# A change to a kernel

A Trainium2 kernel in raw Bass. Each change is traced through the code before it is run; then its result is given, and at the end why.

## The inputs

The reference program's inputs, by name, type and shape:

~~~text
x: float32 [32, 100, 256]
ctx_1024: float32 [32, 361, 256]
L0_xattn_Wq: float32 [256, 256]
L0_xattn_bq: float32 [256]
L0_xattn_Wkv: float32 [256, 512]
L0_xattn_bkv: float32 [512]
L0_ffn_centroids: float32 [8, 256]
L0_ffn_ln_g: float32 [8, 256]
L0_ffn_ln_b: float32 [8, 256]
L0_ffn_w1: float32 [8, 1024, 256]
L0_ffn_b1: float32 [8, 1024]
L0_ffn_w2: float32 [8, 256, 1024]
L0_ffn_b2: float32 [8, 256]
L1_xattn_Wq: float32 [256, 256]
L1_xattn_bq: float32 [256]
L1_xattn_Wk: float32 [256, 256]
L1_xattn_bk: float32 [256]
L1_xattn_Wv: float32 [256, 256]
L1_xattn_bv: float32 [256]
L1_xattn_Wo: float32 [256, 256]
L1_xattn_bo: float32 [256]
L1_xattn_g0: float32 [256]
L1_xattn_b0: float32 [256]
L1_xattn_g1: float32 [256]
L1_xattn_b1: float32 [256]
L1_ffn_Wg: float32 [8, 256]
L1_ffn_W1: float32 [8, 1024, 256]
L1_ffn_b1: float32 [8, 1024]
L1_ffn_Wo: float32 [256, 512]
L1_ffn_bo: float32 [256]
~~~

## The kernel

This version passes the check below. Parts that the changes do not touch are left out, as marked.

~~~python
from contextlib import ExitStack
import concourse.bass as bass
from concourse import mybir
ALU = mybir.AluOpType
ACT = mybir.ActivationFunctionType
F32 = mybir.dt.float32
BF16 = mybir.dt.bfloat16
F32R = mybir.dt.float32r
I32 = mybir.dt.int32
AX_X = mybir.AxisListType.X
NB, LQ, LK, D = 32, 100, 361, 256
DC = D // 128
LKP = LK + LK % 2
KTILES = [(0, 121), (121, 120), (241, 120)]
E = 8
F = 1024
FC = F // 128
GH = F // 2
TOK = NB * LQ
FLAT = TOK // 128
# ... lines 21 to 24 left out
NT1 = slot_tiles(2 * TOK)
NTMAX = 64
EARLY, LISTED = 4, 1
KEPT = {"before": [LQ, LQ], "ones": [128, 128], "run": [128, E, NB], "pref": [LQ, E], "tile_no": [128, NTMAX],
# ... lines 29 to 31 left out
        self.r, self.p, self.low = r, p, low
# ... lines 33 to 55 left out
def stage_semaphore(nc, sems, name):
    sems.append(nc.alloc_semaphore(name=name))
# ... lines 58 to 63 left out
        self.engine, self.sem, self.base, self.n = engine, sem, 0, 0
# ... lines 65 to 72 left out
def attention(nc, layer, t, env):
# ... lines 74 to 76 left out
    PER = DC * HT
# ... lines 78 to 80 left out
    NP = H // 2
# ... lines 82 to 89 left out
    def place(pos):
        r, t = pos // PER, pos % PER
        return slice(ROWS * r, ROWS * r + ROWS), t // HT, t % HT
    def head_at(pos):
        rows, chunk, m = place(pos)
# ... lines 95 to 97 left out
    with ExitStack() as ctx:
        def sb(name, shape, dt=F32):
            return ctx.enter_context(nc.sbuf_tensor(tag + name, shape, dt))
        def sem(name):
            return stage_semaphore(nc, sems, tag + name)
# ... lines 103 to 106 left out
        ident = sb("ident", [128, 128])
# ... lines 108 to 149 left out
        keep = sb("keep", [LQ, D])
        rows = sb("rows", [128, DC, E])
        if layer == 1:
# ... lines 153 to 159 left out
            gidx = [sb(f"gidx{p}", [LQ, 1], I32) for p in range(2)]
# ... lines 161 to 223 left out
        dve_turns = sem("dve_turns")
        pool_turns = env["pool_turns"]
# ... lines 226 to 234 left out
        gidx_ready = sem("gidx_ready")
        first = [(bq, t["bq"]), (bk, t["bk"]), (ident, t["ident"]), (wq, t["wq"])]
# ... lines 237 to 249 left out
        def _(sp):
# ... lines 251 to 257 left out
            def store(b):
                sp.wait_ge(keep_ready, b.count(1, 1))
                sp.dma_start(t["keep"][bass.ds(b.at * LQ, LQ), :], keep[:]).then_inc(keep_stored, 16)
                if layer == 1:
                    sp.wait_ge(x3_ready, b.count(1, 1))
                    sp.dma_start(t["x_rows"][bass.ds(b.at * LQ, LQ), :],
                                 X[0:LQ, bass.ds(b.at, 1), :].rearrange("q o d -> q (o d)")).then_inc(x_stored, 16)
# ... lines 265 to 299 left out
        def _(pe):
# ... lines 301 to 354 left out
            def score_rows(b, j):
# ... lines 356 to 361 left out
                for half in range(2):
                    rows, chunk, m = place(half * NP + j)
# ... lines 364 to 372 left out
            def scores(b, s):
# ... lines 374 to 382 left out
                for r in range(GROUPS):
                    rows = place(PER * r)[0]
                    nc.tensor.matmul(ST[0:n, r, 0:PER * LQ], ones_bf[rows, 0:n], MXM[rows, :, :, :],
                                     start=True, stop=False)
                for k, (K, Q) in enumerate(((KT[b.p], QM[b.p]), (KT[b.p], QL), (KL[b.p], QM[b.p]))):
                    for t in range(0, PER, HT):
                        for r in range(GROUPS):
                            rows, chunk, _ = place(PER * r + t)
# ... lines 391 to 439 left out
            def step(b, fr, ahead, back, tail):
                nxt, nxt2, prev = b.plus(1), b.plus(2), b.plus(-1)
                def rows_of(*pairs):
# ... lines 443 to 643 left out
        def _(pool):
# ... lines 645 to 694 left out
                nc.gpsimd.tensor_copy(gidx[b.p][:], env["slots"][:, bass.ds(b.at, 1)]).then_inc(gidx_ready, 1)
            def gather(b):
                pool.wait_ge(gidx_ready, b.count(1, 1))
                wait_apart()
                nc.gpsimd.indirect_dma_start(yg[b.p][:], None, t["ys"], bass.IndirectOffsetOnAxis(gidx[b.p][:], 0)
                                             ).then_inc(yg_loaded[b.p], 16)
# ... lines 701 to 735 left out
            def residual1(b):
                row = X[0:LQ, bass.ds(b.at, 1), :].rearrange("q o d -> q (o d)")
                pool.wait_ge(o3_ready, b.count(1, 1))
                nc.gpsimd.tensor_tensor(row, row, o3[:], ALU.add).then_inc(x3_ready, 1)
# ... lines 740 to 808 left out
        def _(dve):
            V_ = nc.vector
            link = Links(dve, dve_own[0])
            def wait_apart():
                dve.sem_inc(dve_turns, 1)
# ... lines 814 to 819 left out
            def variance(k, b):
# ... lines 821 to 825 left out
                V_.tensor_scalar(ve[k][:], mv[k][:, 1:2], LN_EPS, None, ALU.add).then_inc(var_ready[k], 1)
# ... lines 827 to 830 left out
            def input_stats(b):
                if layer == 1:
                    dve.wait_ge(yg_loaded[b.p], b.r * 16 + 16)
                    V_.scalar_tensor_tensor(xrow(b), yg[b.p][:], env["alpha"][:, bass.ds(b.at, 1)], xrow(b),
                                            ALU.mult, ALU.add).then_inc(x2_done, 1)
                    dve.wait_ge(x2_done, b.count(1, 1))
                norm_stats(0, b, xrow(b))
            def masked_queries(b):
                if b.low >= 2:
                    dve.wait_ge(st_ps, b.count(NS, -NS))
                for h in range(DC):
                    dve.wait_ge(qf_ready, b.count(DC, h + 1))
                    V_.tensor_tensor(
                        QM[b.p][:, h], qf[:, h, :].unsqueeze(1).to_broadcast([128, HT, LQ]),
                        mask[:].unsqueeze(2).to_broadcast([128, HT, LQ]), ALU.mult).then_inc(qm_ready, 1)
# ... lines 846 to 860 left out
            def normalise(b):
# ... lines 862 to 866 left out
                V_.tensor_tensor(o[:].rearrange("q (h d) -> q h d", h=H), mm[:, :, 0:HD],
                                 rs[:].unsqueeze(2).to_broadcast([LQ, H, HD]), ALU.mult).then_inc(norm_read, 1)
# ... lines 869 to 881 left out
            def shifted(out, k, shift):
                return V_.scalar_tensor_tensor(out, out, rstd[k][:], shift, ALU.mult, ALU.add)
# ... lines 884 to 887 left out
            def tail1c(b):
                rstd_of(1, b)
                shifted(o1[:], 1, b0b[:]).then_inc(o1_ready, 1)
# ... lines 891 to 906 left out
            def end1(b, part):
                if part == 0:
                    rstd_of(2, b)
                    shifted(o3[:], 2, b1b[:]).then_inc(o3_ready, 1)
# ... lines 911 to 985 left out
        link.sem, link.base, link.n = own[1], (i - LOOP_FROM // 2) * per, 0
# ... lines 987 to 989 left out
    link.sem, link.base, link.n = own[2], 0, 0
# ... lines 991 to 993 left out
def routing(nc, layer, t, env):
    NT = (NT0, NT1)[layer]
# ... lines 996 to 998 left out
    with ExitStack() as ctx:
        def sb(name, shape, dt=F32):
            return ctx.enter_context(nc.sbuf_tensor(tag + name, shape, dt))
        def sem(name):
            return stage_semaphore(nc, sems, tag + name)
        before, ones, run, pref, tile_no, tok_no, ident = (env["kept"][n] for n in KEPT)
# ... lines 1005 to 1018 left out
        val = [sb(f"val{k}", [LQ, NB]) for k in range(2)]
        den = sb("den", [LQ, NB])
# ... lines 1021 to 1024 left out
        seqs = sb("seqs", [LQ, 2, NB], BF16)
        in_row = [sb("in_row0", [LQ, 128, NB], BF16)]
        in_tile = [sb("in_tile0", [LQ, 3, NT, NB], BF16)]
        if layer == 0:
            rows_of = sb("rows_of", [LQ, 128, NB], BF16)
            tiles_of = sb("tiles_of", [LQ, NT, NB], BF16)
        else:
            spare = env["high"][0:LQ, EARLY:E].rearrange("q e c f -> q (e c f)").bitcast(BF16)
            ends = [0, 128 * NB, 128 * NB + NT * NB, 2 * 128 * NB + NT * NB, 2 * 128 * NB + 4 * NT * NB]
            rows_of, tiles_of, row1, tile1 = (spare[:, a:z] for a, z in zip(ends, ends[1:]))
            rows_of, row1 = (v.rearrange("q (r b) -> q r b", b=NB) for v in (rows_of, row1))
            tiles_of = tiles_of.rearrange("q (j b) -> q j b", b=NB)
            in_row.append(row1)
            in_tile.append(tile1.rearrange("q (a j b) -> q a j b", a=3, b=NB))
        tok_f = sb("tok_f", [128, NT])
# ... lines 1040 to 1047 stand in the diff
        flat_ps = sem("flat_ps")
        by_seq_ready = sem("by_seq_ready")
        by_seq_stored = sem("by_seq_stored")
# ... lines 1051 to 1053 left out
        act_done = sem("act_done")
        mask_ready = sem("mask_ready")
        counted = sem("counted")
# ... lines 1057 to 1063 stand in the diff
        def _(sp):
            for dst, src in consts:
                sp.dma_start(dst[:], src).then_inc(loaded, 16)
# ... lines 1067 to 1070 left out
            if layer == 1:
                sp.wait_ge(by_seq_ready, 1)
                sp.dma_start(t["lists"].rearrange("k b q -> b k q"), by_seq[:]).then_inc(by_seq_stored, 16)
                sp.wait_ge(by_seq_stored, 16)
                sp.dma_start(env["flat"][:], t["lists"].rearrange("k b q -> k (b q)").rearrange(
                    "k (p i) -> p k i", i=FLAT)).then_inc(flat_loaded, 16)
                sp.wait_ge(flat_loaded, 16)
        @block.scalar
        def _(act):
            act.wait_ge(act_ready, 1)
            if layer == 0:
                nc.scalar.activation(env["alpha"][:], top[:], ACT.Sigmoid).then_inc(act_done, 1)
            else:
                nc.scalar.activation(pr[:], w[:], ACT.Exp).then_inc(act_done, 1)
# ... lines 1085 to 1091 stand in the diff
            pe.wait_ge(mask_ready, 1)
            nc.tensor.matmul(PS[0:LQ, 0, 0:BE], before[:], MM[:].rearrange("q b e -> q (b e)"),
                             start=True, stop=True)
            nc.tensor.matmul(PS[:, 1, 0:BE], ones[0:LQ, :], MM[:].rearrange("q b e -> q (b e)"),
                             start=True, stop=True).then_inc(counted, 1)
# ... lines 1097 to 1104 stand in the diff
                for b in range(NB):
                    if b == NB // 2:
                        pe.wait_ge(slots_ready, 2 * k + 2)
                    last = nc.tensor.matmul(PS[:, 2, 0:2 * NT], in_row[k][:, :, b],
# ... lines 1109 to 1112 left out
        def _(dve):
# ... lines 1114 to 1124 left out
                link(V_.tensor_copy(env["tile_e"][:], fl[:]))
# ... lines 1126 to 1135 left out
            else:
# ... lines 1137 to 1146 left out
                link(V_.tensor_copy(val[1][:], top[:]))
                link(V_.tensor_tensor(MM[:], M[0][:], M[1][:], ALU.add))
                V_.tensor_tensor(den[:], val[0][:], val[1][:], ALU.add).then_inc(mask_ready, 1)
                dve.wait_ge(mask_ready, 1)
# ... lines 1151 to 1157 stand in the diff
            link(V_.tensor_tensor_scan(upto[:].rearrange("p e b -> p (e b)"), run[:].rearrange("p e b -> p (e b)"),
                                       tot[:].rearrange("p e b -> p (e b)"), 0.0, ALU.mult, ALU.add))
            link(V_.tensor_scalar(count[:], upto[:, :, NB - 1], 127.0, None, ALU.add))
# ... lines 1161 to 1165 left out
            link(V_.tensor_tensor(pos[:], PS[0:LQ, 0, 0:BE].rearrange("q (b e) -> q b e", e=E),
                                  upto[0:LQ].rearrange("q e b -> q b e"), ALU.add))
            link(V_.tensor_tensor(pos[:], pos[:], over_b(tbase, LQ), ALU.add))
            for k in range(layer + 1):
# ... lines 1170 to 1178 stand in the diff
                link(V_.tensor_copy(row_b[:], row_i[:]))
                if k == 0:
                    dve.wait_ge(loaded, 16 * len(consts))
                for half in range(2):
# ... lines 1183 to 1194 left out
            if layer == 1:
                for e in range(LISTED):
                    dve.wait_ge(high_ready, e + 1)
                    V_.tensor_tensor(env["low"][:, e], env["w1"][:, e], env["high"][:, e], ALU.subtract
                                     ).then_inc(env["split"], 1)
                dve.wait_ge(high_ready, EARLY)
# ... lines 1201 to 1211 stand in the diff
def expert_tiles(nc, t, env):
    NT = NT0
# ... lines 1214 to 1217 left out
    with ExitStack() as ctx:
        def sb(name, shape, dt=F32):
            return ctx.enter_context(nc.sbuf_tensor(tag + name, shape, dt))
        def sem(name):
            return stage_semaphore(nc, sems, tag + name)
        w2 = env["w1"][:].rearrange("p e c f -> p e (c f)")
        ident = env["kept"]["ident"]
        lng, lnb, b1, b2 = (dst for dst, _ in env["small"])
        small_loaded, SMALL = env["small_loaded"], 16 * len(env["small"])
        xs = [sb(f"xs{p}", [128, D]) for p in range(2)]
# ... lines 1228 to 1240 left out
        PY = ctx.enter_context(nc.psum_tensor(tag + "PY", [128, 2, 512], F32))
        rows_loaded = [sem(f"rows_loaded{p}") for p in range(2)]
        x_ps = sem("x_ps")
        xT_ready = sem("xT_ready")
        h_ps = sem("h_ps")
# ... lines 1246 to 1253 left out
        y_ready = sem("y_ready")
# ... lines 1255 to 1257 left out
            return engine.value_load(env["tile_e"][0:1, bass.ds(j, 1)], min_val=0, max_val=E - 1)
        @block.sync
        def _(sp):
            def up_weights(j, p, first):
                e = expert_of(sp, j)
                if not first:
                    sp.wait_ge(h_ps, j * 2 - 2)
                sp.dma_start(wS[p][:].rearrange("p c f -> p (c f)"),
                             t["w1"][:, bass.ds(e, 1)].rearrange("p o c f -> p (o c f)")).then_inc(w_staged[p], 16)
            def store(j, p):
                sp.wait_ge(y_ready, j + 1)
                sp.dma_start(t["ys"][bass.ds(j * 128, 128), :], y[p][:]).then_inc(y_stored[p], 16)
# ... lines 1270 to 1283 left out
        def _(pool):
            def gather(j):
                if j >= 2:
                    pool.wait_ge(x_ps, j - 1)
                nc.gpsimd.indirect_dma_start(xs[j % 2][:], None, t["keep"],
                                             bass.IndirectOffsetOnAxis(env["toks"][:, j:j + 1], 0)
                                             ).then_inc(rows_loaded[j % 2], 16)
# ... lines 1291 to 1304 left out
        def _(pe):
            def rows(j, p, r, first):
                pe.wait_ge(rows_loaded[p], r * 16 + 16)
# ... lines 1308 to 1312 left out
            def up(j, p, r, far):
# ... lines 1314 to 1318 left out
                for g in range(G):
# ... lines 1320 to 1323 left out
                    if g % 4 == 3:
                        last.then_inc(h_ps, 1)
            def down(j, p, far):
                pe.wait_ge(h_low_pool, j + 1)
                pe.wait_ge(w2_low_ready, j + 1)
                if far >= 2:
                    pe.wait_ge(y_ready, j - 1)
                steps = [(g, h, w) for g in range(G) for h, w in ((hT_high, w2_high), (hT_high, w2_low), (hT_low, w2_high))]
                for k, (g, h, w) in enumerate(steps):
                    last = nc.tensor.matmul(PY[:, p, 0:D], h[p][:, g, :], w[p][:, g, :],
                                            start=(k == 0), stop=(k == len(steps) - 1))
                last.then_inc(y_ps, 1)
# ... lines 1336 to 1353 left out
        def _(act):
            def hidden(j, p, far):
                e = expert_of(act, j)
                act.wait_ge(h_ps, j * 2 + 1)
# ... lines 1358 to 1363 left out
            def hidden_high(j, p):
                act.wait_ge(hT_act, j + 1)
                act.wait_ge(hT_dve, j + 1)
                nc.scalar.activation(hT_high[p][:].rearrange("p g q -> p (g q)"),
                                     hT[p][:].rearrange("p g q -> p (g q)"), ACT.Copy).then_inc(h_high, 1)
# ... lines 1369 to 1393 left out
        def _(dve):
            V_ = nc.vector
            def columns(j, first):
                e = expert_of(dve, j)
                dve.wait_ge(x_ps, j + 1)
                if not first:
                    dve.wait_ge(h_ps, j * 2)
                for c in range(DC):
                    a = V_.tensor_scalar(xT[:, c, :], PX[:, c * 128:(c + 1) * 128],
                                         lng[:, bass.ds(e * DC + c, 1)], lnb[:, bass.ds(e * DC + c, 1)],
                                         ALU.mult, ALU.add)
                a.then_inc(xT_ready, 1)
            def hidden(j, p, far):
                e = expert_of(dve, j)
                dve.wait_ge(h_ps, j * 2 + 2)
# ... lines 1409 to 1420 left out
            def finish(j, p, r, low):
# ... lines 1422 to 1426 left out
                V_.tensor_tensor(y[p][:], PY[:, p, 0:D], row, ALU.add).then_inc(y_ready, 1)
# ... lines 1428 to 1451 left out
    end_stage(nc, sems)
def gated_tiles(nc, t, env):
# ... lines 1454 to 1460 stand in the diff
    with ExitStack() as ctx:
        def sb(name, shape, dt=F32):
            return ctx.enter_context(nc.sbuf_tensor(tag + name, shape, dt))
        def sem(name):
            return stage_semaphore(nc, sems, tag + name)
        w1, high, low, b1, ident = env["w1"], env["high"], env["low"], env["second_buf"], env["kept"]["ident"]
# ... lines 1467 to 1482 stand in the diff
        PX = ctx.enter_context(nc.psum_tensor(tag + "PX", [128, 512], F32))
        PH = ctx.enter_context(nc.psum_tensor(tag + "PH", [128, 2, 2, 512], F32))
# ... lines 1485 to 1492 stand in the diff
        xT_ready = sem("xT_ready")
        high_ready = sem("high_ready")
        xr_loaded = [sem(f"xr_loaded{p}") for p in range(DEEP)]
        xr_ready = sem("xr_ready")
        h_ps = sem("h_ps")
        sig_in = sem("sig_in")
# ... lines 1499 to 1508 stand in the diff
        gT_sb = sem("gT_sb")
# ... lines 1510 to 1516 stand in the diff
        def expert_of(engine, j):
# ... lines 1518 to 1547 stand in the diff
            for p in range(DEEP):
# ... lines 1549 to 1582 stand in the diff
                pe.wait_ge(rows_loaded[p], r * 16 + 16)
                if not first:
# ... lines 1585 to 1588 left out
            def up(j, e, p, far):
# ... lines 1590 to 1598 left out
                last.then_inc(h_ps, 1)
# ... lines 1600 to 1606 left out
            with pe.Fori(1, (NT - 1) // DEEP) as i:
                for p in range(DEEP):
                    e = expert_of(pe, i * DEEP + p)
                    rows(i * DEEP + (p + 1), (p + 1) % DEEP, i + (p + 1) // DEEP, False)
                    up(i * DEEP + p, e, p % 2, 2)
            for j in range((NT - 1) // DEEP * DEEP, NT):
                e = expert_of(pe, j)
# ... lines 1614 to 1643 stand in the diff
                act.wait_ge(sig_in, j + 1)
                if not first:
                    act.wait_ge(h_ready, j)
                nc.scalar.activation(sg[:], ab[:, GH:F], ACT.Sigmoid).then_inc(sig_done, 1)
            def high_columns(j, p, first):
                act.wait_ge(x_ps, j + 1)
                if not first:
                    act.wait_ge(h_ps, j - 1)
                nc.scalar.activation(xTh[p][:].rearrange("p c q -> p (c q)"), PX[:, 0:D], ACT.Copy).then_inc(xT_high, 1)
            for e in range(EARLY, E):
                nc.scalar.activation(high[:, e], w1[:, e], ACT.Copy).then_inc(high_ready, 1)
# ... lines 1655 to 1664 left out
                    sigmoid(i * 2 + p, False)
            for j in range((NT - 2) // 2 * 2, NT):
# ... lines 1667 to 1695 stand in the diff
            def columns(j, p, first):
                dve.wait_ge(xT_high, j + 1)
                if not first:
                    dve.wait_ge(h_ps, j - 1)
                V_.tensor_tensor(xTl[p][:].rearrange("p c q -> p (c q)"), PX[:, 0:D],
                                 xTh[p][:].rearrange("p c q -> p (c q)"), ALU.subtract).then_inc(xT_ready, 1)
            def split(e):
                if e >= EARLY:
                    dve.wait_ge(high_ready, e + 1 - EARLY)
                V_.tensor_tensor(low[:, e], w1[:, e], high[:, e], ALU.subtract).then_inc(env["split"], 1)
            def biased(j, p, first):
                e = expert_of(dve, j)
                bias = b1[:, bass.ds(e, 1), :].rearrange("p o f -> p (o f)")
                dve.wait_ge(h_ps, j + 1)
                if not first:
                    dve.wait_ge(h_ready, j)
                V_.tensor_tensor(ab[:, GH:F], PH[:, p, 1, :], bias[:, GH:F], ALU.add).then_inc(sig_in, 1)
                V_.tensor_tensor(ab[:, 0:GH], PH[:, p, 0, :], bias[:, 0:GH], ALU.add).then_inc(h_read, 1)
            def gated(j, p, r, first):
                dve.wait_ge(h_read, j + 1)
                dve.wait_ge(sig_done, j + 1)
# ... lines 1717 to 1734 stand in the diff
            dve.wait_ge(ssum_ready, 1)
            columns(0, 0, True)
            columns(1, 1, True)
# ... lines 1738 to 1784 stand in the diff
            return ctx.enter_context(nc.sbuf_tensor(name, shape, dt))
        X = sb("X", [128, NB, D])
# ... lines 1787 to 1802 stand in the diff
            io = {"x": t["x"], "ctx": t["ctx"], "keep": t["keep"], "x_rows": t["x_rows"], "ys": t.get("ys"),
                  "w1": t["E1_w1"] if layer else t["E0_w2"].rearrange("p e (c g) d -> p e c (g d)", c=DC)}
            env["slots"] = slots[0]
            attention(nc, layer, {**consts, **io, **mine}, env)
            env["slots"] = slots
            mine = {n[3:]: a for n, a in t.items() if n.startswith(f"E{layer}_")}
            with ExitStack() as inner:
                if layer == 0:
                    second = None
                    env["second"] = []
                    places = [inner.enter_context(nc.sbuf_tensor(f"e0_{n}", shape, F32)) for n, shape in (
                        ("lng", [128, E * DC]), ("lnb", [128, E * DC]), ("b1", [128, E * FC]), ("b2", [128, E, D]))]
                    sources = (mine["lng"], mine["lnb"], mine["b1"], mine["b2"].partition_broadcast(128))
                    env["small"] = [(p[:], s) for p, s in zip(places, sources)]
                    env["small_loaded"] = inner.enter_context(nc.semaphore("small_loaded0"))
                else:
# ... lines 1819 to 1824 stand in the diff
                env["second_buf"] = second
                env["second_loaded"] = inner.enter_context(nc.semaphore(f"second_loaded{layer}"))
                shared = {n: t[n] for n in ("keep", "gated", "out_rows", "x_rows", "lists")}
                routing(nc, layer, {**consts, **shared}, env)
# ... lines 1829 to 1833 left out
def constants():
# ... lines 1835 to 1837 left out
    rows = np.ones((128, 1), np.float32)
    half = mybir.dt.np(BF16)
    each = np.ones((LQ, 1, NB), half)
    return {
# ... lines 1842 to 1844 left out
        "run": np.tile((np.arange(NB) > 0).astype(np.float32), (128, E, 1)),
        "pref": rows[0:LQ] * (E - np.arange(E, dtype=np.float32)),
        "tile_no": rows * np.arange(NTMAX, dtype=np.float32),
# ... lines 1848 to 1853 stand in the diff
def layouts(a):
    import numpy as np
    def chunks(w):
        return w.reshape(-1, 128, w.shape[-1]).transpose(1, 0, 2)
    def columns(v):
        return v.reshape(-1, 128).T
# ... lines 1860 to 1895 left out
~~~

## The check

Each version is built for the chip and then run in the instruction-level simulator with its race detector on. The run must end, and the outputs must be finite and agree with the reference within bounds. A version can fail by a data race, a semaphore race, a deadlock, NaN or inf, wrong values, a read of memory that it has not written, or a refusal by the build. The simulator fills memory that was never written with NaN and refuses most reads of bytes that still belong to an earlier tile.

## Change 1, to the kernel above

~~~diff
--- before.py
+++ after.py
@@ -1040,8 +1040,11 @@
         seq_f = sb("seq_f", [128, NT])
         if layer == 1:
             second = sb("second_choice", [128, NT])
-            by_token = sb("by_token", [LQ, 4, NB])
-            by_seq = sb("by_seq", [NB, 4, LQ])
+            by_token = sb("by_token", [LQ, 2, NB])
+            by_seq = sb("by_seq", [NB, 2, LQ])
+            seq_1 = sb("seq_1", [128, NT])
+            tok_1 = sb("tok_1", [128, NT])
+            slot_no = sb("slot_no", [128, NT])
         PS = ctx.enter_context(nc.psum_tensor(tag + "PS", [128, 4, 512], F32))
         loaded = sem("loaded")
         flat_ready = sem("flat_ready")
@@ -1057,7 +1060,9 @@
         slots_ready = sem("slots_ready")
         listed = sem("listed")
         high_ready = sem("high_ready")
-        consts = [(rows_of, t["rows_of"]), (tiles_of, t["tiles_of"][:, 0:NT]), (seqs, t["seqs"])]
+        consts = [(rows_of, t["rows_of"]), (tiles_of, t["tiles_of"][:, 0:NT]), (seqs, t["seqs_up" if layer else "seqs"])]
+        if layer == 1:
+            consts.append((slot_no, t["slot_no"]))
         block = ctx.enter_context(nc.Block())
         AFF = env["aff"]
         @block.sync
@@ -1085,7 +1090,7 @@
                 for e in range(EARLY):
                     nc.scalar.activation(env["high"][:, e], env["w1"][:, e], ACT.Copy).then_inc(high_ready, 1)
                 act.wait_ge(flat_ps, 1)
-                nc.scalar.activation(by_seq[:].rearrange("b k q -> b (k q)"), PS[0:NB, 3, 0:4 * LQ], ACT.Copy
+                nc.scalar.activation(by_seq[:].rearrange("b k q -> b (k q)"), PS[0:NB, 3, 0:2 * LQ], ACT.Copy
                                      ).then_inc(by_seq_ready, 1)
         @block.tensor
         def _(pe):
@@ -1097,8 +1102,8 @@
             for k in range(layer + 1):
                 pe.wait_ge(slots_ready, 2 * k + 1)
                 if k == 1:
-                    pe.wait_ge(flat_ready, 4)
-                    for a in range(4):
+                    pe.wait_ge(flat_ready, 2)
+                    for a in range(2):
                         last = nc.tensor.transpose(PS[0:NB, 3, a * LQ:(a + 1) * LQ], by_token[:, a, :],
                                                    ident[0:LQ, 0:LQ])
                     last.then_inc(flat_ps, 1)
@@ -1151,7 +1156,7 @@
                 link(V_.tensor_scalar(den[:], den[:], 1e-9, None, ALU.add))
                 link(V_.reciprocal(den[:], den[:]))
                 for k in range(2):
-                    V_.tensor_tensor(by_token[:, 2 + k, :], val[k][:], den[:], ALU.mult).then_inc(flat_ready, 1)
+                    V_.tensor_tensor(by_token[:, k, :], val[k][:], den[:], ALU.mult).then_inc(flat_ready, 1)
                 dve.wait_ge(flat_ready, 2)
             dve.wait_ge(counted, 1)
             link(V_.tensor_copy(tot[:].rearrange("p e b -> p b e"), PS[:, 1, 0:BE].rearrange("p (b e) -> p b e", e=E)))
@@ -1170,9 +1175,6 @@
                 link(V_.tensor_tensor(w[:], pos[:], M[k][:], ALU.mult))
                 link(V_.tensor_reduce(den[:], w[:], AX_X, ALU.add))
                 link(V_.tensor_copy(env["slots"][k][:], den[:]))
-                if layer == 1:
-                    V_.tensor_copy(by_token[:, k, :], den[:]).then_inc(flat_ready, 1)
-                    dve.wait_ge(flat_ready, 3 + k)
                 link(V_.tensor_scalar(tile_i[:], env["slots"][k][:], 7, None, ALU.logical_shift_right))
                 link(V_.tensor_scalar(row_i[:], env["slots"][k][:], 127, None, ALU.bitwise_and))
                 link(V_.tensor_copy(tile_b[:], tile_i[:]))
@@ -1201,11 +1203,20 @@
             dve.wait_ge(listed, 1)
             link(V_.tensor_copy(seq_f[:], PS[:, 2, 0:NT]))
             if layer == 1:
-                link(V_.tensor_scalar(second[:], seq_f[:], float(NB), None, ALU.is_ge))
-                link(V_.scalar_tensor_tensor(seq_f[:], second[:], float(-NB), seq_f[:], ALU.mult, ALU.add))
-            link(V_.tensor_copy(tok_f[:], PS[:, 2, NT:2 * NT]))
-            link(V_.scalar_tensor_tensor(tok_f[:], seq_f[:], float(LQ), tok_f[:], ALU.mult, ALU.add))
-            link(V_.tensor_copy(env["toks"][:, 0:NT], tok_f[:]))
+                link(V_.tensor_scalar(second[:], seq_f[:], float(NB + 1), None, ALU.is_ge))
+                link(V_.scalar_tensor_tensor(seq_1[:], second[:], float(-NB), seq_f[:], ALU.mult, ALU.add))
+                link(V_.tensor_copy(tok_1[:], PS[:, 2, NT:2 * NT]))
+                link(V_.scalar_tensor_tensor(tok_f[:], seq_1[:], float(LQ), tok_1[:], ALU.mult, ALU.add))
+                link(V_.tensor_scalar(tok_f[:], tok_f[:], float(-LQ), 0.0, ALU.add, ALU.max))
+                link(V_.tensor_copy(env["toks"][:, 0:NT], tok_f[:]))
+                link(V_.scalar_tensor_tensor(tok_f[:], seq_f[:], float(LQ), tok_1[:], ALU.mult, ALU.add))
+                link(V_.scalar_tensor_tensor(seq_1[:], tok_f[:], float(LQ), slot_no[:], ALU.is_lt, ALU.mult))
+                link(V_.tensor_tensor(tok_f[:], tok_f[:], seq_1[:], ALU.add))
+                link(V_.tensor_copy(env["places"][:, 0:NT], tok_f[:]))
+            else:
+                link(V_.tensor_copy(tok_f[:], PS[:, 2, NT:2 * NT]))
+                link(V_.scalar_tensor_tensor(tok_f[:], seq_f[:], float(LQ), tok_f[:], ALU.mult, ALU.add))
+                link(V_.tensor_copy(env["toks"][:, 0:NT], tok_f[:]))
             if layer == 0:
                 dve.wait_ge(act_done, 1)
     end_stage(nc, sems)
@@ -1454,7 +1465,7 @@
     NT = NT1
     G = GH // 128
     DEEP = 4
-    RING = 4
+    BLOCKS = (0, 1, 2, 4, 8, 16, FLAT)
     FIRST = 3
     tag = "g1_"
     sems = []
@@ -1467,16 +1478,20 @@
         wo = sb("wo", [128, G, D])
         b2 = sb("b2", [128, D])
         ssum = sb("ssum", [128, FLAT])
-        where = sb("where", [128, 2, FLAT], I32)
-        gidx = [sb(f"gidx{p}", [128, 1], I32) for p in range(DEEP)]
         xs = [sb(f"xs{p}", [128, D]) for p in range(DEEP)]
         xTh = [sb(f"xTh{p}", [128, DC, 128], F32R) for p in range(2)]
         xTl = [sb(f"xTl{p}", [128, DC, 128], F32R) for p in range(2)]
         ab = sb("ab", [128, F])
         sg = sb("sg", [128, GH])
-        hs = [sb(f"hs{p}", [128, GH]) for p in range(2)]
-        GR = [w1[:, p, 0, :].rearrange("q (k f) -> q k f", k=2) for p in range(RING)]
-        comb = [sb(f"comb{p}", [128, GH]) for p in range(2)]
+        hs = [sb(f"hs{p}", [128, GH]) for p in range(DEEP)]
+        early = w1[:].rearrange("q (k e) c f -> q k (e c f)", k=2).rearrange("q k (i f) -> q k i f", f=GH)
+        late = nc.alloc_sbuf_tensor_at(tag + "late", [128, 2, FLAT - 16, GH], F32, offset=env["high_at"])
+        def rows_at(k, b, n=1):
+            return early[:, k, b:b + n, :] if b < 16 else late[:, k, b - 16:b - 16 + n, :]
+        def row_at(k, b):
+            return rows_at(k, b).rearrange("q o f -> q (o f)")
+        def block_of(b):
+            return max(i for i in range(len(BLOCKS) - 1) if BLOCKS[i] <= b)
         xr = [sb(f"xr{p}", [128, D]) for p in range(DEEP)]
         gT = [sb(f"gT{p}", [128, G, 128]) for p in range(2)]
         y = [sb(f"y{p}", [128, D]) for p in range(DEEP)]
@@ -1485,8 +1500,6 @@
         PT = ctx.enter_context(nc.psum_tensor(tag + "PT", [128, 512], F32))
         PY = ctx.enter_context(nc.psum_tensor(tag + "PY", [128, 2, 512], F32))
         small_loaded = sem("small_loaded")
-        turns = env["pool_turns"]
-        gidx_ready = sem("gidx_ready")
         rows_loaded = [sem(f"rows_loaded{p}") for p in range(DEEP)]
         x_ps = sem("x_ps")
         xT_high = sem("xT_high")
@@ -1499,10 +1512,9 @@
         h_read = sem("h_read")
         sig_done = sem("sig_done")
         h_ready = sem("h_ready")
-        g_stored = [sem(f"g_stored{p}") for p in range(2)]
+        g_stored = [sem(f"g_stored{p}") for p in range(DEEP)]
         ssum_ready = sem("ssum_ready")
-        where_ready = sem("where_ready")
-        g_loaded = [sem(f"g_loaded{p}") for p in range(RING)]
+        g_loaded = [sem(f"g_loaded{i}") for i in range(len(BLOCKS) - 1)]
         part_ready = sem("part_ready")
         comb_ready = sem("comb_ready")
         gT_ps = sem("gT_ps")
@@ -1510,7 +1522,6 @@
         y_ps = sem("y_ps")
         y_ready = sem("y_ready")
         y_stored = [sem(f"y_stored{p}") for p in range(DEEP)]
-        dve_turns = sem("dve_turns")
         small = [(wo, t["wo"]), (b2, t["b2"].partition_broadcast(128))]
         SMALL = 16 * len(small)
         block = ctx.enter_context(nc.Block())
@@ -1518,30 +1529,26 @@
             return engine.value_load(env["tile_e"][0:1, bass.ds(j, 1)], min_val=0, max_val=E - 1)
         @block.sync
         def _(sp):
-            def store(j, p):
-                sp.wait_ge(h_ready, j + 1)
-                sp.dma_start(t["gated"][bass.ds(j * 128, 128), :], hs[p][:]).then_inc(g_stored[p], 16)
             def load_x(b, p):
-                sp.dma_start(xr[p][:], t["x_rows"].rearrange("(p i) d -> p i d", i=FLAT)[:, bass.ds(b, 1), :].rearrange(
+                sp.dma_start(xr[p][:], t["x_rows"].rearrange("(p i) d -> p i d", i=FLAT)[:, b:b + 1, :].rearrange(
                     "p o d -> p (o d)")).then_inc(xr_loaded[p], 16)
             for dst, src in small:
                 sp.dma_start(dst[:], src).then_inc(small_loaded, 16)
             for p in range(DEEP):
                 load_x(p, p)
-            with sp.Fori(0, NT // 2) as i:
-                for p in range(2):
-                    store(i * 2 + p, p)
-            for j in range(NT // 2 * 2, NT):
-                store(j, j % 2)
+            for p in range(DEEP):
+                sp.wait_ge(g_stored[p], 16 * len(range(p, NT, DEEP)))
+            sp.wait_ge(sig_done, NT)
+            sp.wait_ge(h_ps, NT)
+            for i, (b, end) in enumerate(zip(BLOCKS, BLOCKS[1:])):
+                for k in range(2):
+                    rows = t["gated"][LQ + k * TOK:LQ + (k + 1) * TOK].rearrange("(p i) f -> p i f", i=FLAT)
+                    sp.dma_start(rows_at(k, b, end - b), rows[:, b:end]).then_inc(g_loaded[i], 16)
             def store_out(b, p):
                 sp.wait_ge(y_ready, b + 1)
-                sp.dma_start(t["out_rows"].rearrange("(p i) d -> p i d", i=FLAT)[:, bass.ds(b, 1), :].rearrange(
+                sp.dma_start(t["out_rows"].rearrange("(p i) d -> p i d", i=FLAT)[:, b:b + 1, :].rearrange(
                     "p o d -> p (o d)"), y[p][:]).then_inc(y_stored[p], 16)
-            with sp.Fori(0, FLAT // DEEP - 1) as i:
-                for p in range(DEEP):
-                    store_out(i * DEEP + p, p)
-                    load_x(i * DEEP + (p + DEEP), p)
-            for b in range((FLAT // DEEP - 1) * DEEP, FLAT):
+            for b in range(FLAT):
                 store_out(b, b % DEEP)
                 if b + DEEP < FLAT:
                     load_x(b + DEEP, b % DEEP)
@@ -1549,34 +1556,22 @@
                 sp.wait_ge(y_stored[p], 16 * len(range(p, FLAT, DEEP)))
         @block.gpsimd
         def _(pool):
-            def gather(j, p, first):
-                if not first:
+            def gather(j):
+                if j >= DEEP:
                     pool.wait_ge(x_ps, j - (DEEP - 1))
-                pool.sem_inc(turns, 1)
-                nc.gpsimd.tensor_copy(gidx[p][:], env["toks"][:, bass.ds(j, 1)]).then_inc(gidx_ready, 1)
-                pool.wait_ge(gidx_ready, j + 1)
-                pool.sem_inc(turns, 1)
-                nc.gpsimd.indirect_dma_start(xs[p][:], None, t["keep"], bass.IndirectOffsetOnAxis(gidx[p][:], 0)
-                                             ).then_inc(rows_loaded[p], 16)
-            def pair_of_rows(b):
-                if b >= RING:
-                    pool.wait_ge(comb_ready, b - RING + 1)
-                for k in range(2):
-                    nc.gpsimd.indirect_dma_start(GR[b % RING][:, k], None, t["gated"],
-                                                 bass.IndirectOffsetOnAxis(where[:, k, b:b + 1], 0)
-                                                 ).then_inc(g_loaded[b % RING], 16)
+                nc.gpsimd.indirect_dma_start(xs[j % DEEP][:], None, t["keep"],
+                                             bass.IndirectOffsetOnAxis(env["toks"][:, j:j + 1], 0)
+                                             ).then_inc(rows_loaded[j % DEEP], 16)
+            def place(j):
+                pool.wait_ge(h_ready, j + 1)
+                nc.gpsimd.indirect_dma_start(t["gated"], bass.IndirectOffsetOnAxis(env["places"][:, j:j + 1], 0),
+                                             hs[j % DEEP][:], None).then_inc(g_stored[j % DEEP], 16)
             for j in range(DEEP):
-                gather(j, j, True)
-            with pool.Fori(1, NT // DEEP) as i:
-                for p in range(DEEP):
-                    gather(i * DEEP + p, p, False)
-            for j in range(NT // DEEP * DEEP, NT):
-                gather(j, j % DEEP, False)
-            pool.wait_ge(g_stored[0], 16 * ((NT + 1) // 2))
-            pool.wait_ge(g_stored[1], 16 * (NT // 2))
-            pool.wait_ge(where_ready, 1)
-            for b in range(FLAT):
-                pair_of_rows(b)
+                gather(j)
+            for j in range(NT):
+                if j + DEEP < NT:
+                    gather(j + DEEP)
+                place(j)
         @block.tensor
         def _(pe):
             def rows(j, p, r, first):
@@ -1614,30 +1609,27 @@
                 if j + 1 < NT:
                     rows(j + 1, (j + 1) % DEEP, (j + 1) // DEEP, False)
                 up(j, e, j % 2, 2)
-            def turn(b, p, low):
+            def turn(b):
                 pe.wait_ge(comb_ready, b + 1)
-                if low >= 1:
+                if b >= 1:
                     pe.wait_ge(gT_sb, b)
                 for g in range(G):
-                    last = nc.tensor.transpose(PT[:, g * 128:(g + 1) * 128], comb[p][:, g * 128:(g + 1) * 128], ident[:])
+                    last = nc.tensor.transpose(PT[:, g * 128:(g + 1) * 128], row_at(0, b)[:, g * 128:(g + 1) * 128], ident[:])
                 last.then_inc(gT_ps, 1)
-            def down(b, p, low):
+            def down(b):
+                p = b % 2
                 pe.wait_ge(gT_sb, b + 1)
-                if low >= 2:
+                if b >= 2:
                     pe.wait_ge(y_ready, b - 1)
                 for g in range(G):
                     last = nc.tensor.matmul(PY[:, p, 0:D], gT[p][:, g, :], wo[:, g, :],
                                             start=(g == 0), stop=(g == G - 1))
                 last.then_inc(y_ps, 1)
-            turn(0, 0, 0)
-            for b in range(2):
-                turn(b + 1, 1 - b, 1)
-                down(b, b, b)
-            with pe.Fori(1, FLAT // 2) as i:
-                for p in range(2):
-                    turn(i * 2 + (p + 1), 1 - p, 2)
-                    down(i * 2 + p, p, 2)
-            down(FLAT - 1, (FLAT - 1) % 2, 2)
+            turn(0)
+            for b in range(FLAT):
+                if b + 1 < FLAT:
+                    turn(b + 1)
+                down(b)
         @block.scalar
         def _(act):
             def sigmoid(j, first):
@@ -1667,29 +1659,21 @@
                 if j + 2 < NT:
                     high_columns(j + 2, j % 2, False)
                 sigmoid(j, False)
-            def shared(b, p, r):
-                act.wait_ge(g_loaded[p], r * 32 + 32)
-                nc.scalar.activation(GR[p][:, 1, :], GR[p][:, 1, :], ACT.Copy, scale=share1[:, bass.ds(b, 1)]
-                                     ).then_inc(part_ready, 1)
-            def turned(b, p, far):
+            share1 = env["flat"][:, 1, :]
+            def shared(b):
+                act.wait_ge(g_loaded[block_of(b)], 32)
+                nc.scalar.activation(row_at(1, b), row_at(1, b), ACT.Copy, scale=share1[:, b:b + 1]).then_inc(part_ready, 1)
+            def turned(b):
                 act.wait_ge(gT_ps, b + 1)
-                if far >= 2:
+                if b >= 2:
                     act.wait_ge(y_ps, b - 1)
-                nc.scalar.activation(gT[p][:].rearrange("p g q -> p (g q)"), PT[:], ACT.Copy).then_inc(gT_sb, 1)
-            share1 = env["flat"][:, 3, :]
-            shared(0, 0, 0)
-            shared(1, 1, 0)
-            for b in range(DEEP):
-                shared(b + 2, (b + 2) % RING, (b + 2) // RING)
-                turned(b, b % 2, b)
-            with act.Fori(1, (FLAT - 2) // DEEP) as i:
-                for p in range(DEEP):
-                    shared(i * DEEP + (p + 2), (p + 2) % RING, i + (p + 2) // RING)
-                    turned(i * DEEP + p, p % 2, 2)
-            for b in range((FLAT - 2) // DEEP * DEEP, FLAT):
+                nc.scalar.activation(gT[b % 2][:].rearrange("p g q -> p (g q)"), PT[:], ACT.Copy).then_inc(gT_sb, 1)
+            shared(0)
+            shared(1)
+            for b in range(FLAT):
                 if b + 2 < FLAT:
-                    shared(b + 2, (b + 2) % RING, (b + 2) // RING)
-                turned(b, b % 2, 2)
+                    shared(b + 2)
+                turned(b)
         @block.vector
         def _(dve):
             V_ = nc.vector
@@ -1717,18 +1701,12 @@
                 if not first:
                     dve.wait_ge(g_stored[p], r * 16)
                 V_.tensor_tensor(hs[p][:], ab[:, 0:GH], sg[:], ALU.mult).then_inc(h_ready, 1)
-            def shifted(b, p, r):
-                dve.wait_ge(xr_loaded[p], r * 16 + 16)
-                dve.sem_inc(dve_turns, 1)
-                V_.scalar_tensor_tensor(xr[p][:], b2[:], ssum[:, bass.ds(b, 1)], xr[p][:], ALU.mult, ALU.add
-                                        ).then_inc(xr_ready, 1)
             def tile(j, p, r, far, last):
-                biased(j, p, far == 0)
+                biased(j, p % 2, far == 0)
                 if not last:
-                    columns(j + 2, p, False)
-                gated(j, p, r, far < 2)
-            V_.tensor_copy(where[:], env["flat"][:, 0:2, :]).then_inc(where_ready, 1)
-            V_.tensor_tensor(ssum[:], env["flat"][:, 2, :], env["flat"][:, 3, :], ALU.add).then_inc(ssum_ready, 1)
+                    columns(j + 2, p % 2, False)
+                gated(j, p, r, far < DEEP)
+            V_.tensor_tensor(ssum[:], env["flat"][:, 0, :], env["flat"][:, 1, :], ALU.add).then_inc(ssum_ready, 1)
             for e in range(LISTED, FIRST):
                 split(e)
             dve.wait_ge(small_loaded, SMALL)
@@ -1738,47 +1716,40 @@
             for e in range(FIRST, E):
                 split(e)
             dve.wait_ge(env["second_loaded"], 16 * len(env["second"]))
-            for j in range(2):
+            for j in range(DEEP):
                 tile(j, j, 0, j, False)
-            with dve.Fori(1, (NT - 2) // 2) as i:
-                for p in range(2):
-                    tile(i * 2 + p, p, i, 2, False)
-            for j in range((NT - 2) // 2 * 2, NT):
-                tile(j, j % 2, j // 2, 2, j + 2 >= NT)
-            def combine(b, p, r, far):
+            with dve.Fori(1, (NT - 2) // DEEP) as i:
+                for p in range(DEEP):
+                    tile(i * DEEP + p, p, i, DEEP, False)
+            for j in range((NT - 2) // DEEP * DEEP, NT):
+                tile(j, j % DEEP, j // DEEP, DEEP, j + 2 >= NT)
+            share0 = env["flat"][:, 0, :]
+            def combine(b):
                 dve.wait_ge(part_ready, b + 1)
-                if far >= 2:
-                    dve.wait_ge(gT_ps, b - 1)
-                dve.sem_inc(dve_turns, 1)
-                V_.scalar_tensor_tensor(comb[p % 2][:], GR[p][:, 0, :], share0[:, bass.ds(b, 1)], GR[p][:, 1, :],
+                V_.scalar_tensor_tensor(row_at(0, b), row_at(0, b), share0[:, b:b + 1], row_at(1, b),
                                         ALU.mult, ALU.add).then_inc(comb_ready, 1)
-            def total(b, p, r, far):
-                shifted(b, p, r)
+            def total(b):
+                p, r = b % DEEP, b // DEEP
+                dve.wait_ge(xr_loaded[p], r * 16 + 16)
+                V_.scalar_tensor_tensor(xr[p][:], b2[:], ssum[:, b:b + 1], xr[p][:], ALU.mult, ALU.add
+                                        ).then_inc(xr_ready, 1)
                 dve.wait_ge(y_ps, b + 1)
-                if far >= DEEP:
+                if r >= 1:
                     dve.wait_ge(y_stored[p], r * 16)
                 dve.wait_ge(xr_ready, b + 1)
-                V_.tensor_tensor(y[p][:], PY[:, p % 2, 0:D], xr[p][:], ALU.add).then_inc(y_ready, 1)
-            share0 = env["flat"][:, 2, :]
-            combine(0, 0, 0, 0)
-            combine(1, 1, 0, 1)
-            for b in range(DEEP):
-                combine(b + 2, (b + 2) % RING, (b + 2) // RING, 2)
-                total(b, b, 0, b)
-            with dve.Fori(1, (FLAT - 2) // DEEP) as i:
-                for p in range(DEEP):
-                    combine(i * DEEP + (p + 2), (p + 2) % RING, i + (p + 2) // RING, 2)
-                    total(i * DEEP + p, p, i, DEEP)
-            for b in range((FLAT - 2) // DEEP * DEEP, FLAT):
+                V_.tensor_tensor(y[p][:], PY[:, b % 2, 0:D], xr[p][:], ALU.add).then_inc(y_ready, 1)
+            combine(0)
+            combine(1)
+            for b in range(FLAT):
                 if b + 2 < FLAT:
-                    combine(b + 2, (b + 2) % RING, (b + 2) // RING, 2)
-                total(b, b % DEEP, b // DEEP, DEEP)
+                    combine(b + 2)
+                total(b)
     end_stage(nc, sems)
 def program(nc, t):
     t["keep"] = nc.dram_tensor("keep_rows", (TOK, D), F32, kind="Internal").ap()
-    t["gated"] = nc.dram_tensor("gated_rows", (NT1 * 128, GH), F32, kind="Internal").ap()
+    t["gated"] = nc.dram_tensor("gated_rows", (LQ + 2 * TOK + NT1 * 128, GH), F32, kind="Internal").ap()
     t["x_rows"] = nc.dram_tensor("x_rows", (TOK, D), F32, kind="Internal").ap()
-    t["lists"] = nc.dram_tensor("lists", (4, NB, LQ), F32, kind="Internal").ap()
+    t["lists"] = nc.dram_tensor("lists", (2, NB, LQ), F32, kind="Internal").ap()
     t["out_rows"] = t["out"].rearrange("b q d -> (b q) d")
     with ExitStack() as ctx:
         def sb(name, shape, dt=F32):
@@ -1787,16 +1758,17 @@
         affs = sb("affs", [LQ, NB, E])
         kept = {n: sb(f"kept_{n}", shape) for n, shape in KEPT.items()}
         alpha = sb("alpha", [LQ, NB])
-        flat = sb("flat", [128, 4, FLAT])
+        flat = sb("flat", [128, 2, FLAT])
         slots = [sb(f"slots{k}", [LQ, NB], I32) for k in range(2)]
         toks = sb("toks", [128, NTMAX], I32)
+        places = sb("places", [128, NTMAX], I32)
         tile_e = sb("tile_e", [128, NTMAX], I32)
         pool_turns = ctx.enter_context(nc.semaphore("pool_turns"))
         env = {"pool_turns": pool_turns, "kept": kept, "X": X, "aff": affs, "alpha": alpha, "flat": flat,
-               "slots": slots, "toks": toks, "tile_e": tile_e}
+               "slots": slots, "toks": toks, "places": places, "tile_e": tile_e}
         env["w1_at"] = (nc.sbuf_base + 31) // 32 * 32
         env["w1"] = sb("w1", [128, E, DC, F])
-        consts = {n: t[n] for n in (*KEPT, "rows_of", "tiles_of", "seqs")}
+        consts = {n: t[n] for n in (*KEPT, "rows_of", "tiles_of", "seqs", "seqs_up", "slot_no")}
         for layer in range(2):
             ys = nc.dram_tensor("tile_rows", (NT0 * 128, D), F32, kind="Internal").ap() if layer == 0 else None
             mine = {n[3:]: a for n, a in t.items() if n.startswith(f"A{layer}_")}
@@ -1819,6 +1791,7 @@
                     second = X[:].rearrange("p b d -> p (b d)").rearrange("p (e f) -> p e f", e=E)
                     env["second"] = [(second, mine["b1"].partition_broadcast(128))]
                     env["small"] = []
+                    env["high_at"] = (nc.sbuf_base + 31) // 32 * 32
                     env["high"] = inner.enter_context(nc.sbuf_tensor("w1_high", [128, E, DC, F], F32R))
                     env["low"] = nc.alloc_sbuf_tensor_at("w1_low", [128, E, DC, F], F32R, offset=env["w1_at"])
                     env["split"] = inner.enter_context(nc.semaphore("w1_split"))
@@ -1848,6 +1821,8 @@
         "rows_of": np.arange(128).astype(half)[None, :, None] * each,
         "tiles_of": np.arange(NTMAX).astype(half)[None, :, None] * each,
         "seqs": np.arange(2 * NB).astype(half).reshape(1, 2, NB) * np.ones((LQ, 1, 1), half),
+        "slot_no": (LQ + 2 * TOK + p[:, None] + 128 * np.arange(NT1)[None, :]).astype(np.float32),
+        "seqs_up": (1 + np.arange(2 * NB)).astype(half).reshape(1, 2, NB) * np.ones((LQ, 1, 1), half),
         "tok_no": q[:, None].astype(np.float32),
         "A0_mask": (p[:, None] % ROWS // 16 == np.arange(ROWS // 16)[None, :]).astype(np.float32),
     }
~~~

### Trace

1. Hunks in order.
 - Routing buffers: `by_token`, `by_seq` go from 4 lists to 2; `seq_1`, `tok_1`, `slot_no` are new.
 - `consts`: layer 1 takes `seqs_up` and a fourth entry, `slot_no`.
 - ACT copy of PS bank 3 is 2*LQ wide; PE makes 2 transposes after `flat_ready` 2.
 - DVE: weights go to `by_token[:, k]`; slot copies and their waits are removed.
 - DVE tail: new arithmetic for `toks`, new `places`.
 - Gated stage: `BLOCKS`, four `hs`, no `comb`/`where`/`gidx`, `early` over `w1`, `late` over `high`; four `g_stored`, six `g_loaded`.
 - SP: no `hs` store; twelve block loads. Pool: scatter through `places`. PE, ACT, DVE second phases unrolled.
 - Program: `gated` has LQ + 2*TOK + NT1*128 rows, `lists` 2, `flat` 2, `places`, `high_at`; constants `slot_no`, `seqs_up`.

2. Index values. A filled slot of choice k, sequence b, token q yields `seq_f` = 1 + 32k + b and `tok_1` = q. For k=0, b=0, q=0: seq 1; `is_ge` 33 is 0; 1*100 + 0 - 100 = 0. For k=1, b=31, q=99: seq 64, second 1, `seq_1` 32, 3299 - 100 = 3199 = TOK - 1. An empty slot gives 0*100 + 0 - 100, and `ALU.max` with 0.0 makes 0. The gather stays inside `keep`. The sequence numbers, up to 64, and the token numbers, up to 99, are exact in bf16.

3. Scatter rows. `seq_f*LQ + tok_1` is 100 for the first and 6499 for the last, so filled slots use rows 100..6499. Can a filled one trip the test `is_lt` 100? Its minimum is exactly 100, so no. An empty slot has 0 < 100, and adds `slot_no` = 6500 + p + 128*j, at most 6499 + 128*NT1, the last row of `gated`. Every place is distinct, so the Trainium skill's warning in "DMA: Bandwidth & Descriptors" on repeated scatter indices is respected. Every row 100..6499 that is later read is written once per token and choice.

4. Buffer order in the new DVE tail. `seq_1` is overwritten after `toks` has been copied; each line is in `link(...)`, the wrapper of the whole dependent chain. `tok_f` is updated in place elementwise. `slot_no` is written by SP; DVE passes `dve.wait_ge(loaded, 16 * len(consts))` at k == 0, now 64 in layer 1, exactly four DMAs. DVE reads PS bank 2 while ACT may read bank 3, separate banks.

5. Does any `flat_ready` wait still expect 4? DVE increments it in the `for k in range(2)` share loop, two in all, and waits for 2; PE waits for 2. The removed 3 + k waits had their increments removed with them. `den` is rewritten only after that wait. In layer 1, PS bank 3 gets columns 0..199 and ACT copies 200 of them; the `start` clearing of bank 3 does not touch the open accumulation in bank 2. `lists` (2, 32, 100) reshapes to 3200 = 128*25 per list, matching `flat` [128, 2, 25]. Consumers now use 0 and 1: `share0`, `share1`, `ssum`. Consistent.

6. Overlays. `w1` per partition is 8*2*1024*4 = 65536 bytes. Split by k=2: 8192 floats, 16 rows of 512, so `early` is [128, 2, 16, 512]. `late` is 2*9*512*4 = 36864 bytes, within `high`'s 65536. Blocks are 1, 1, 2, 4, 8, 9 rows; the first five end at 16, so no block spans both. `high_at` is taken immediately before `high` is allocated, with the formula by which `w1_at` serves `low`.

7. Does anything still read `w1`, `low` or `high` when the block loads land? PE matmuls of `up` read the two halves; SP waits `h_ps` NT, and `h_ps` is raised once per `up`. Matmuls complete in program order, so NT covers all. DVE's splits wrote `low` and read `high`; their increments on `env["split"]` are what the early tiles depend on, though PE's wait on it is in a left-out line. A printed route exists also: SP's `g_stored` waits follow `place`, which follows `h_ready` from DVE, issued after all `split(e)`. Is this completion too, not mere issue? `h_ready` is raised at the completion of DVE work that stands behind all `split(e)` in DVE's strict FIFO queue. The printed lines leave no reader after it. `b1` lies in `X`, outside both overlays.

8. Pool order. `gather(j)` for j=0..3, then trip 0: `gather(4)` waits `x_ps` 1, `place(0)` waits `h_ready` 1. In trip j the gather waits `x_ps` j+1, i.e. the transpose that read `xs[j % 4]`; that transpose needs rows gathered four trips earlier. `gated(4)` waits `g_stored[0]` 16, from `place(0)`, already reachable. No cycle. A last trip NT-1 does only the place. Offsets are int32 columns of `places` and `toks`, written in the routing stage, which ends with `end_stage`.

9. `hs` and `g_stored`. `gated(j)` writes `hs[j%4]` after `g_stored[j%4]` reaches 16*(j//4). Middle trip i=5, p=2: j=22, wait 80, five scatters done (2, 6, 10, 14, 18). Scatter j+4 cannot be issued before scatter j has landed, so one DMA per semaphore is in flight. SP's wait is 16*len(range(p, NT, 4)), the full count. Fori ends at j = (NT-2)//4*4 - 1 at most NT-3, so `columns(j + 2)` is at most NT-1; the tail's `last` stops it. `p % 2` retains parity for PH, `xTh` and `xTl`.

10. Do four unordered scatters race in DRAM? Up to four can be in flight, all into `gated`, with no wait between them. By step 3 their rows are disjoint, so no byte is shared. A detector that took the whole tensor as each scatter's target would object; how it bounds an indirect write is not printed, so this remains the residual doubt.

11. Second phase reads. Each `g_loaded[i]` gets 2*16; ACT waits 32 before scaling `row_at(1, b)`. b=0: block 0; b=15: block 4; b=24: block 5. Two DMAs share the semaphore, but the wait takes the full sum, so a partial count cannot satisfy it. DVE combines after `part_ready` b+1, inheriting both loads, and writes `row_at(0, b)`. PE transposes after `comb_ready` b+1. Each row has its own bytes, so the removed `gT_ps` wait on `comb` has nothing left to guard. All DVE SBUF inputs start at partition 0.

12. PSUM and `gT`. `turn(b)` waits `gT_sb` b, so PT was emptied of b-1. `turned(b)` waits `y_ps` b-1, freeing `gT[b%2]` from `down(b-2)`. `down(b)` waits `y_ready` b-1, so `total(b-2)` has left PY bank b%2. First trips: shared 0, 1, 2, turned 0; combine 0, 1, 2, total 0; turn 0, turn 1, down 0. `turn(1)` needs turned 0, which needs only turn 0. Last: turn(24), down(23), down(24), total(24). No cycle. `total` b=24: p=0, r=6, `xr_loaded[0]` 112 (b = 0, 4, ..., 24 is seven loads), `y_stored[0]` 96 after six stores.

13. `xr` reuse: `load_x(b+4)` follows `y_ready` b+1, after `total(b)` read `xr`. Removed `turns` and `dve_turns` increments have no visible wait in this stage. `load_x` takes static slices with the same row grouping.

14. Space. Gated: two more `hs` add 4096 bytes, `comb` removed gives 4096 back, `where` and `gidx` go too. Outer buffers: `flat` drops 200 bytes, `places` adds 256. Growth is small, the total cannot be formed.

15. Weighing: indices, counts, overlays and PSUM turns all close. The riskiest new access is the block load over `w1` and `high`, closed by `sp.wait_ge(h_ps, NT)`; next are the concurrent scatters, closed by the distinct `slot_no` values. The forecast is a pass, with a race on the scatters as the likeliest failure.

Verdict before the run: it passes the check (chance of passing: 82 in 100).

### Result

The version passed the check. It also gave the right result on a Trainium2 chip.

## Why change 1 passed

A near version failed with a data race:

~~~text
RaceCondition: Single-core race (core 0)
WRITE(gated_rows) without proper synchronization with prior op WRITE(gated_rows) that updates g1_g_stored1 to 224, but this WRITE only waited on g1_g_stored1 >= 208 since its last clear or decrement (96 increments before that are not counted). Both are SDMA packets (numbered per (queue, engine) ring, over the whole run, in the order their producers registered them): prior is packets on SWDGE queue 0 (qPoolDynamic) engines 0,1,2,3,4,5,6,7,8,9,10,11,12,13,14,15 (#174 on engine 0); current is packets on SWDGE queue 0 (qPoolDynamic) engines 0,1,2,3,4,5,6,7,8,9,10,11,12,13,14,15 (#175 on engine 0): [cut]
[cut]
~~~

From that version to this one:

~~~diff
--- before.py
+++ after.py
@@ -1045,4 +1045,5 @@
             seq_1 = sb("seq_1", [128, NT])
             tok_1 = sb("tok_1", [128, NT])
+            slot_no = sb("slot_no", [128, NT])
         PS = ctx.enter_context(nc.psum_tensor(tag + "PS", [128, 4, 512], F32))
         loaded = sem("loaded")
@@ -1061,4 +1062,6 @@
         high_ready = sem("high_ready")
         consts = [(rows_of, t["rows_of"]), (tiles_of, t["tiles_of"][:, 0:NT]), (seqs, t["seqs_up" if layer else "seqs"])]
+        if layer == 1:
+            consts.append((slot_no, t["slot_no"]))
         block = ctx.enter_context(nc.Block())
         AFF = env["aff"]
@@ -1208,4 +1211,6 @@
                 link(V_.tensor_copy(env["toks"][:, 0:NT], tok_f[:]))
                 link(V_.scalar_tensor_tensor(tok_f[:], seq_f[:], float(LQ), tok_1[:], ALU.mult, ALU.add))
+                link(V_.scalar_tensor_tensor(seq_1[:], tok_f[:], float(LQ), slot_no[:], ALU.is_lt, ALU.mult))
+                link(V_.tensor_tensor(tok_f[:], tok_f[:], seq_1[:], ALU.add))
                 link(V_.tensor_copy(env["places"][:, 0:NT], tok_f[:]))
             else:
@@ -1743,5 +1748,5 @@
 def program(nc, t):
     t["keep"] = nc.dram_tensor("keep_rows", (TOK, D), F32, kind="Internal").ap()
-    t["gated"] = nc.dram_tensor("gated_rows", (LQ + 2 * TOK, GH), F32, kind="Internal").ap()
+    t["gated"] = nc.dram_tensor("gated_rows", (LQ + 2 * TOK + NT1 * 128, GH), F32, kind="Internal").ap()
     t["x_rows"] = nc.dram_tensor("x_rows", (TOK, D), F32, kind="Internal").ap()
     t["lists"] = nc.dram_tensor("lists", (2, NB, LQ), F32, kind="Internal").ap()
@@ -1764,5 +1769,5 @@
         env["w1_at"] = (nc.sbuf_base + 31) // 32 * 32
         env["w1"] = sb("w1", [128, E, DC, F])
-        consts = {n: t[n] for n in (*KEPT, "rows_of", "tiles_of", "seqs", "seqs_up")}
+        consts = {n: t[n] for n in (*KEPT, "rows_of", "tiles_of", "seqs", "seqs_up", "slot_no")}
         for layer in range(2):
             ys = nc.dram_tensor("tile_rows", (NT0 * 128, D), F32, kind="Internal").ap() if layer == 0 else None
@@ -1817,4 +1822,5 @@
         "tiles_of": np.arange(NTMAX).astype(half)[None, :, None] * each,
         "seqs": np.arange(2 * NB).astype(half).reshape(1, 2, NB) * np.ones((LQ, 1, 1), half),
+        "slot_no": (LQ + 2 * TOK + p[:, None] + 128 * np.arange(NT1)[None, :]).astype(np.float32),
         "seqs_up": (1 + np.arange(2 * NB)).astype(half).reshape(1, 2, NB) * np.ones((LQ, 1, 1), half),
         "tok_no": q[:, None].astype(np.float32),
~~~

The easiest place to break is an empty slot. Its `seq_f` and `tok_1` are both 0, so `seq_f * LQ + tok_1` is 0, and every empty slot of every tile would scatter to row 0 of `gated`. Scatters of different tiles are not ordered with each other. `gated(j)` waits `g_stored[p]` for `r * 16`, which covers only the scatter four tiles back, so up to four can be in flight.

The near version lacked the line with `ALU.is_lt, ALU.mult` on `slot_no`. Its message names two WRITEs of `gated_rows` on the Pool queue. The prior one raises `g1_g_stored1` to 224, the fourteenth scatter on that semaphore, tile 53. The current one had waited only for 208, thirteen scatters, which is what `gated(53)` waits for. The current tile is likely 54, since the packets are #174 and #175. The shared bytes are likely row 0.

Here a filled slot keeps 100 to 6499, and an empty one adds `LQ + 2 * TOK + p + 128 * j`, from 6500 up, with `NT1 * 128` rows added to `gated`. No two slots share a row.

The rule is in the skill page on DMA: nothing orders DMAs across the 16 engines by itself, and a wait on the earlier one's semaphore does. The same page wants indices unique within one DMA. The message shows that the detector applies the first of these.

The trace in hindsight. Steps 3 and 10 decided it: filled slots use rows 100 to 6499, empty ones distinct rows from 6500, so the four scatters that can be in flight share no byte. Step 10 left open how the detector bounds an indirect write. The near version's race and this pass, whose scatters have the same waits, show that it did not treat every unordered pair of scatters into `gated` as a conflict. Step 7 rested partly on a left-out line, PE's wait on `env["split"]`; the clean simulator and chip runs are consistent with its conclusion but do not print that line. Step 14 formed no space total; the build accepted the kernel.

To carry over. When ordered stores become indirect scatters with several in flight, compute the row that padding slots get, within one scatter and across the unordered ones, and check that each is distinct and inside the enlarged tensor.
